# A change to a kernel

A Trainium2 kernel in raw Bass. Each change is traced through the code before it is run; then its result is given, and at the end why.

## The inputs

From the reference program:

~~~python
kernel_name = 'mk_xattn_ffn_d1_seqx_r8_828e6c'
~~~

The reference program's inputs, by name, type and shape:

~~~text
x: float32 [64, 128, 128]
ctx_768: float32 [64, 77, 96]
L0_xattn_q_w: float32 [128, 128]
L0_xattn_q_b: float32 [128]
L0_xattn_kv_w: float32 [96, 256]
L0_xattn_kv_b: float32 [256]
L0_xattn_proj_w: float32 [128, 128]
L0_xattn_proj_b: float32 [128]
L0_ffn_gamma: float32 [128]
L0_ffn_beta: float32 [128]
L0_ffn_router_w: float32 [8, 128]
L0_ffn_W1: float32 [8, 128, 512]
L0_ffn_W2: float32 [8, 512, 128]
~~~

## The kernel

This version passes the check below. Parts that the changes do not touch are left out, as marked.

~~~python
from contextlib import ExitStack
import concourse.bass as bass
from concourse import mybir
F = mybir.dt.float32
R = mybir.dt.float32r
U32 = mybir.dt.uint32
ALU = mybir.AluOpType
ACT = mybir.ActivationFunctionType
AX = mybir.AxisListType
NB, S, D = 64, 128, 128
CS, CD = 77, 96
H, HD = 16, 8
E, FF = 8, 512
# ... lines 14 to 20 stand in the diff
TC = 4 * S
KC = 4 * CS
SCALE = float(HD) ** -0.5
EPS = 1e-5
TEMP = 1.5
N_LDW, N_LDV, N_CV = 6 * 16, 13 * 16, 15
SLOTS = "SC0 Pv2 ST0 ON SC1 Pv3 ST1 MT SC2 ST2 PR Pu0 OT SC3 ST3 Pu1"
class Sems:
    def __init__(self, nc, ctx):
        self.nc, self.ctx, self.made = nc, ctx, {}
    def __getitem__(self, name):
        if name not in self.made:
            self.made[name] = self.ctx.enter_context(self.nc.semaphore("s_" + name))
        return self.made[name]
class Waiter:
    def __init__(self, eng, sems):
        self.eng, self.sems, self.met = eng, sems, {}
    def wait_ge(self, name, value):
        if value > self.met.get(name, 0):
            self.met[name] = value
            self.eng.wait_ge(self.sems[name], value)
def stage_order():
    at = lambda c, *names: [(n, c) for n in names] if 0 <= c < NC else []
    gap = lambda n: [None] * n
    def front(c0, i):
        c, n = c0 + 1, c0 + 2
        if i == 0:
            return at(c, "CT", "CH", "CL", "XT", "XP")
        if i == 1:
            return at(c, "KP", "QP", "KH") + at(n, "LX") + at(c, "KL", "QH", "QL") + [None]
        if i == 2:
            two = [("KG", c, 0), ("KG", c, 1), ("KG", c, 2), ("KG", c, 3), ("QG", c, 0), ("QG", c, 1)]
            return (two if 0 <= c < NC else []) + at(n, "A0", "A1", "A2") + (at(n, "WP") if n == 0 else [])
        two = [("QG", c, 2), ("QG", c, 3)]
        return (two if 0 <= c < NC else []) + at(c, "VP") + at(n, "XH")
    def norms(c):
        return (at(c, "B0", "B1", "B2") + gap(5) + at(c, "B3") + gap(9) + at(c, "C0", "C1", "C2") + gap(5) + at(c, "C3")
                + at(c, "XR") + gap(12) + at(c, "XS", "ZT") + gap(4) + at(c, "ZH", "ZL"))
    def router(c):
        return (at(c, "RT") + gap(6) + at(c, "LT") + gap(1) + at(c, "LS") + gap(2) + at(c, "LE") + gap(3)
                + [("TP", c, k) for k in range(13)] + gap(1) + at(c, "RK") + gap(2) + [("TP", c, k) for k in range(13, 17)])
# ... lines 62 to 68 stand in the diff
    def counted(c):
# ... lines 70 to 81 stand in the diff
        for steps in tails:
            put(steps.pop(0) if steps else None)
    ok = lambda b: 0 <= b < NB
    for t in range(-8, NB + 4):
        c0, i = divmod(t, 4)
        if i == 1 and 0 <= c0 - 2 < NC:
            tails[0] += norms(c0 - 2)
        if i == 1 and 0 <= c0 - 3 < NC:
            tails[1] += router(c0 - 3)
        if t >= 4 and t % 6 == 4 and t // 6 < E:
            put(("WL", t // 6))
        if t >= 5 and t % 6 in (5, 0) and (t - 5) // 6 < E:
            put(("WS", (t - 5) // 6, 0 if t % 6 == 5 else 1))
        near = front(c0, i)
        steps = []
        if t % 2 == 1 and ok(t + 1):
            put(("KD", (t + 1) // 2))
        if t % 2 == 0 and ok(t):
            steps.append(("QD", t // 2))
        of = {"SC": ("SC", t), "ST": ("ST", t - 2), "Pv": ("PV", t - 3), "Pu": ("PV", t - 2), "ON": ("ON", t - 4),
              "MT": ("MT", t - 1), "PR": ("PR", t - 4), "OT": ("OT", t - 3)}
        for s in SLOTS.split():
            name, b = of[s[:2]]
            if ok(b):
                steps.append((name, b, int(s[2:])) if s[2:] else (name, b))
        n = max(len(steps), 1)
        fed = 0
        for k in range(n):
            if k < len(steps):
                put(steps[k])
            while near and fed < len(near) * (k + 1) // n:
                put(near[fed])
                fed += 1
            go()
        for step in near[fed:]:
            put(step)
# ... lines 118 to 128 stand in the diff
def bank_uses(order):
    uses, taken, n, late = {}, [0, 0, 0], 0, False
    for step in order:
        late = late or step[0] == "BT"
        if step[0] in BANKED:
            k = 2 if late else n % 3
            uses[step] = (k, taken[k])
            taken[k] += 1
# ... lines 137 to 152 stand in the diff
            out.append(("BT", u + 1))
        k2 = k - LAG
        if 0 <= k2 < 4 * NBLK:
            u2, f2 = divmod(k2, 4)
# ... lines 157 to 178 stand in the diff
        sems = Sems(nc, st)
        def tile(ctx, name, shape, dt=F, n=1):
            ts = [ctx.enter_context(nc.sbuf_tensor(f"{name}_{i}" if n > 1 else name, shape, dt)) for i in range(n)]
            return ts[0] if n == 1 else ts
        xs = nc.dram_tensor("xs", (E * AREA + (E - 1) * BLK, ROW), F, kind="Internal").ap()
        wsd = nc.dram_tensor("wsd", (E, 4, 128, 512), F, kind="Internal").ap()
        ys = nc.dram_tensor("ys", (2 * NB * S + (2 * E - 1) * BLK, D), F, kind="Internal").ap()
        res = nc.dram_tensor("res", (NB, S, D), F, kind="Internal").ap()
        xn = tile(st, "xn", [128, TC], F, 2)
        tri = tile(st, "tri", [128, 128])
        ones = tile(st, "ones", [128, 128])
        tri24 = tile(st, "tri24", [128, 24, 24])
        places = tile(st, "places", [128, 9])
        p512, eoff = places[:, 0:1], places[:, 1:9]
        eo2 = tile(st, "eo2", [128, 25])
        tokf = tile(st, "tokf", [128, 4], F, 2)
        dst = tile(st, "dst", [128, 4, 8])
        ws = tile(st, "ws", [128, 4, 512], R)
        idf = tile(st, "idf", [128, 128])
        selr = tile(st, "selr", [128, 16, 128], R)
        rwh, rwl = tile(st, "rw", [128, 128], R, 2)
# ... lines 200 to 203 left out
        xTh, xTl = tile(st, "xTs", [128, TC], R, 2)
# ... lines 205 to 213 left out
        zh, zl = tile(st, "zs", [128, TC], R, 2)
# ... lines 215 to 244 left out
        tab = tile(st, "tab", [128, NBLK, 10])
        padi = tile(st, "padi", [128, 8], U32)
        offi = tile(st, "offi", [128, NBLK], U32)
        ebi = tile(st, "ebi", [128, NBLK], U32)
# ... lines 249 to 251 left out
        qwh, qwl = tile(sa, "qws", [128, 128], R, 2)
        kwh, kwl = tile(sa, "kws", [CD, 128], R, 2)
# ... lines 254 to 260 left out
        ch, cl = tile(sa, "cs", [CD, KC], R, 2)
        qf = tile(sa, "qf", [128, TC])
        qh, ql = tile(sa, "qs", [128, TC], R, 2)
        kf = tile(sa, "kf", [128, KC])
        kh, kl = tile(sa, "ks", [128, KC], R, 2)
        qc = tile(sa, "qc", [128, 4, 4, S], R, 2)
        kc = tile(sa, "kc", [128, 4, 4, CS], R, 2)
        qd = tile(sa, "qd", [128, 2, 4, 4, S], R, 2)
        kd = tile(sa, "kd", [128, 2, 4, 4, CS], R, 2)
        v9 = tile(sa, "v9", [CS, 4 * H, 9], F, 2)
        P = tile(sa, "P", [CS, 4 * S], F, 4)
        mx = tile(sa, "mx", [128, 16], F, 2)
        nm = tile(sa, "nm", [16, 128], R, 2)
        osb = tile(sa, "osb", [128, 4, 128], F, 2)
        rd = tile(sa, "rd", [128, 16], F, 2)
        on = tile(sa, "on", [128, 128], F, 2)
        wr = tile(sa, "wr", [128, 2, 512], F, 2)
        oT = tile(sa, "oT", [128, 128], F, 2)
        sa.close()
        sb = ExitStack()
        xb = [xb0] + tile(sb, "xb", [128, 4, ROW], F, 2)
        cum = cum1, tile(sb, "cum2", [128, 24, 24])
        xnb = tile(sb, "xnb", [128, TC], F, 2)
        gh, gl = tile(sb, "gh", [128, TC], R, 2), tile(sb, "gl", [128, TC], R, 2)
# ... lines 285 to 292 stand in the diff
        w4 = tile(sb, "w4", [128, 4, 2], F, NYO + 4)
        to = tile(sb, "to", [128, 4], U32, NYO + 4)
        rr = tile(sb, "rr", [128, NC, TC])
        y0, y1 = tile(sb, "y0", [128, TC], F, 4), tile(sb, "y1", [128, TC], F, 4)
        sb.close()
# ... lines 298 to 307 stand in the diff
        hid = ps + pT
        W2v = W2.rearrange("e (k p) d -> e p k d", p=128)
        lines = lambda a, c: a[TC * c:TC * (c + 1), :].rearrange("(p q) d -> p (q d)", p=128)
        rows_out = out.rearrange("b n d -> (b n) d")
        rows_res = res.rearrange("b n d -> (b n) d")
        def bank(*step):
            s, n = uses[step]
            return pm[s], f"pm{s}", n
        def freed(*step):
            s, n = uses[step]
            return f"pm{s}", n + 1
        qc_done = lambda c, g: freed("QG", c, g)
        kc_done = lambda c, g: freed("KG", c, g)
        block = st.enter_context(nc.Block())
        @block.sync
        def _(eng):
            w = Waiter(eng, sems)
            def load(dst, src, name):
                eng.dma_start(dst, src).then_inc(sems[name], 16)
            def x_load(c):
                load(xin[c % 4][:, :, :], x[4 * c:4 * c + 4].rearrange("b n d -> n b d"), f"lx{c % 4}")
            def c_load(c):
                load(cin[c % 3][:, :, :], ctx_in[4 * c:4 * c + 4].rearrange("b m d -> m b d"), f"lc{c % 3}")
            def LX(c):
# ... lines 332 to 339 left out
            def sel_load(g):
                w.wait_ge("c_sel", g - 1)
                load(stg[g % 2][:, :, :], sel[:, 4 * g - 8:4 * g - 4, :], f"ld_sel{g % 2}")
            def XT(c):
# ... lines 344 to 346 left out
            def KD(p):
# ... lines 348 to 351 left out
                if p >= 2:
                    w.wait_ge("S", 8 * (p - 1))
                for j in range(4):
                    load(kd[s][32 * j:32 * j + 32, :, :, j, :].rearrange("p i g m -> p (i g) m").bitcast(F),
                         kc[c % 2][32 * j:32 * j + 32, i:i + 2, :, :].rearrange("p i g m -> p (i g) m").bitcast(F), f"kd{s}")
            def QD(p):
# ... lines 358 to 363 left out
                for j in range(4):
                    load(qd[s][32 * j:32 * j + 32, :, :, j, :].rearrange("p i g m -> p (i g) m").bitcast(F),
                         qc[c % 2][32 * j:32 * j + 32, i:i + 2, :, :].rearrange("p i g m -> p (i g) m").bitcast(F), f"qd{s}")
            def MT(b):
                p = b // 2
                w.wait_ge(*freed("MT", b))
                w.wait_ge(f"qd{p % 2}", 64 * (p // 2 + 1))
                load(qd[p % 2][24:25, b % 2, :, :, :].rearrange("p g j n -> p (g j) n").bitcast(F), nm[b % 2][:, :].bitcast(F),
                     f"nm{b % 2}")
            def XS(c):
                w.wait_ge("xr", 4 * c + 4)
                load(res[4 * c:4 * c + 4].rearrange("b n d -> n b d"), xr[c % 2][:, :, :], f"sx{c % 2}")
            def WL(e_):
                s = e_ % 2
                w.wait_ge("wlo", 2 * (e_ - 1))
                load(wr[s][:, 0, :], W1[e_], f"wr{s}")
                load(wr[s][:, 1, :].rearrange("p (k d) -> p k d", k=4), W2v[e_], f"wr{s}")
            def WS(e_, k):
                if k:
                    w.wait_ge("wlo", 2 * e_ + 2)
                    load(wsd[e_].rearrange("a p w -> p a w"), ws[:, :, :].bitcast(F), "wst")
            def many(src, lo, hi, top):
                return list(nc.values_load_multi_w_load_instructions(src[0:1, lo:hi], engines=[mybir.EngineType.SP], min_val=0,
                                                                     max_val=top)[1])
            def PD():
                w.wait_ge("padi", 1)
                for at in many(padi, 0, E, E * AREA - BLK):
                    load(xs[bass.ds(at, BLK), :].rearrange("(p q) w -> p (q w)", p=128),
                         spare[0:BLK, :].rearrange("(p q) w -> p (q w)", p=128), "pads")
            at_row, at_exp = {}, {}
            def BX(u):
                if u not in at_row:
                    w.wait_ge("tab", 1 if u < K1 else 2)
                    top = min(u + 4, K1 if u < K1 else NBLK)
                    at_row.update(zip(range(u, top), many(offi, u, top, E * AREA + (E - 2) * BLK)))
                    at_exp.update(zip(range(u, top), many(ebi, u, top, E - 1)))
                    for s in range(2):
                        w.wait_ge(f"sw{s}", 128 * ((NC - 2 - s) // 2 if u < K1 else NC // 2))
                    if u >= K1:
                        w.wait_ge("pads", 16 * (E + 1))
                if u == 1:
                    w.wait_ge(*freed("PR", NB - 1))
                w.wait_ge("bT", u - 2)
                w.wait_ge("w8", u - 2)
                load(flat(xb[u % 3]), xs[bass.ds(at_row[u], BLK), :].rearrange("(p q) w -> p (q w)", p=128), f"xb{u % 3}")
# ... lines 409 to 429 stand in the diff
                load(y1[k][:, :], lines(ys[NB * S:2 * NB * S], c), f"cb{k}")
            x_load(0)
            load(idf[:, :], ident, "ld_id")
            c_load(0)
            for dst, src in ((wst[:, 0, :], qw), (wst[0:CD, 1, :], kw), (wst[:, 2, 0:8], rwT), (cols[:, 0:1], qb),
                             (cols[:, 1:2], kb), (cols[:, 4:5], one24)):
                load(dst, src, "ld_w")
            for g in range(2):
                load(stg[g][:, :, :], sel[:, 8 + 4 * g:12 + 4 * g, :], f"ld_sel{g}")
            for dst, src in ((vwf[:, :], vw), (pwf[:, :], pw), (vbb[:, :], vb), (pbb[:, :], pb), (cols[:, 2:3], gam),
                             (cols[:, 3:4], bet), (iot[:, :, :], iota), (tri[:, :], cst[:, 0:128]),
                             (flat(tri24), cst[:, 128:704]), (places[:, :], cst[:, 704:713]),
                             (eo2[:, :], cst[:, 713:738]), (pair[0][:, 1, :], cst[:, 738:754]), (pair[1][:, 1, :], cst[:, 738:763])):
                load(dst, src, "ld_v")
# ... lines 444 to 450 stand in the diff
            for k in range(4):
                w.wait_ge(f"so{k}", 16 * (NC // 4))
        @block.tensor
        def _(eng):
            w = Waiter(eng, sems)
            def three(dst, wh, wl, xh_, xl, name):
                eng.matmul(dst, wl, xh_, start=True, stop=False)
                eng.matmul(dst, wh, xh_, start=False, stop=False)
                eng.matmul(dst, wh, xl, start=False, stop=True).then_inc(sems[name], 1)
            def XT(c):
                w.wait_ge("ld_id", 16)
                w.wait_ge("xh", 4 * c + 4)
                t, s, n = bank("XT", c)
                w.wait_ge(s, n)
                for i in range(4):
                    ins = eng.transpose(t[:, i * 128:(i + 1) * 128], xh[c % 2][:, i, :], idf[:, :])
                ins.then_inc(sems["xT"], 1)
            def QP(c):
                w.wait_ge("c_lo", 3)
                w.wait_ge(*freed("XT", c))
                t, s, n = bank("QP", c)
                w.wait_ge(s, n)
                three(t[:, :], qwh[:, :], qwl[:, :], xTh[:, :], xTl[:, :], "q")
# ... lines 474 to 481 left out
            def KP(c):
# ... lines 483 to 485 left out
                three(t[:, 0:KC], kwh[:, :], kwl[:, :], ch[:, :], cl[:, :], "k")
# ... lines 487 to 509 left out
            def SC(b, g):
# ... lines 511 to 514 left out
                eng.matmul(ps[k % 2][:, 0:KC], qc[c % 2][:, i, g, :], kd[p % 2][:, b % 2, g, :, :], start=True,
                           stop=True).then_inc(sems["S"], 1)
            def MT(b):
                w.wait_ge("mx", 4 * b + 4)
                t, s, n = bank("MT", b)
# ... lines 520 to 527 left out
            def PV(b, g):
# ... lines 529 to 534 left out
                for j in range(4):
                    ins = eng.matmul(po[32 * j:32 * j + 9, g * 128:(g + 1) * 128], v9[c % 2][:, i * H + 4 * g + j, :],
                                     P[k % 4][:, j * S:(j + 1) * S], start=True, stop=True)
# ... lines 538 to 562 left out
            def RT(c):
                w.wait_ge("zl", c + 1)
                t, s, n = bank("RT", c)
                w.wait_ge(s, n)
                three(t[:, :], rwh[:, :], rwl[:, :], zh[:, :], zl[:, :], "rt")
            def LT(c):
                w.wait_ge(*freed("RT", c))
# ... lines 570 to 581 left out
                ins = eng.matmul(t[:, 0:8], ones[:, :], tsum[c % 2][:, :], start=False, stop=True)
                if c in COUNTED:
                    w.wait_ge("tsum", c + 2)
                    ins = eng.matmul(t[:, 8:16], ones[:, :], tsum[(c + 1) % 2][:, :], start=True, stop=True)
                ins.then_inc(sems["rk"], 1)
            def TM(k):
                w.wait_ge("ta", 13 if k == 1 else 31)
                t, s, n = bank("TM", k)
                w.wait_ge(s, n)
                m = 10 * (K1 if k == 1 else NBLK - K1)
                eng.matmul(t[:, 0:m], ones[:, :], flat(diag)[:, 0:m], start=True, stop=True).then_inc(sems["tm"], 1)
            def BT(u):
                w.wait_ge(f"xb{u % 3}", 16 * (u // 3 + 1))
                w.wait_ge("pm1", before[1])
                w.wait_ge("xnb", u)
                w.wait_ge("yo", min(u - 2, K1))
                for q in range(4):
                    ins = eng.transpose(pm[1][:, q * 128:(q + 1) * 128], xb[u % 3][:, q, 0:128], idf[:, :])
# ... lines 600 to 613 stand in the diff
                    w.wait_ge("osb", NB)
                if f == 0:
# ... lines 616 to 624 stand in the diff
                    w.wait_ge("xnb", u + 3)
                else:
                    w.wait_ge("pm2", taken_a[2])
                    w.wait_ge("yo", u)
                for q in range(4):
                    ins = eng.transpose(pm[1 if u < K1 else 2][:, q * 128:(q + 1) * 128], yT[u % 2][:, q * 128:(q + 1) * 128], idf[:, :])
                ins.then_inc(sems["yX"], 1)
            w.wait_ge("c_v", N_CV)
            stages = {"XT": XT, "QP": QP, "CT": CT, "KP": KP, "QG": QG, "KG": KG, "VP": VP, "SC": SC, "MT": MT, "ST": ST, "PV": PV,
                      "OT": OT, "ON": ON, "PR": PR, "ZT": ZT, "RT": RT, "LT": LT, "RK": RK, "TM": TM, "BT": BT, "M1": M1, "M2": M2,
                      "YT": YT}
            for name, *at in order:
                if name in stages:
                    stages[name](*at)
        @block.scalar
        def _(eng):
            w = Waiter(eng, sems)
            def sel_copy(g):
                w.wait_ge(f"ld_sel{g % 2}", 16 * (g // 2 + 1))
                eng.copy(selr[:, (4 * g + 8) % 16:(4 * g + 8) % 16 + 4, :], stg[g % 2][:, :, :]).then_inc(sems["c_sel"], 1)
            def XT(c):
                t, s, _ = bank("XT", c)
                w.wait_ge("xT", c + 1)
                w.wait_ge("q", c)
                eng.copy(xTh[:, :], t[:, :]).then_inc(sems["xTh"], 1)
# ... lines 650 to 652 left out
            def QP(c):
                t, s, _ = bank("QP", c)
# ... lines 655 to 658 left out
            def CT(c):
                t, s, _ = bank("CT", c)
# ... lines 661 to 663 left out
                eng.copy(cf[c % 2][:, :], t[0:CD, 0:KC]).then_inc(sems[s], 1)
            def KP(c):
                t, s, _ = bank("KP", c)
# ... lines 667 to 672 left out
            def QG(c, g):
                if g % 2 == 0:
                    return
                t, s, _ = bank("QG", c, g)
                w.wait_ge("qc", 4 * c + g + 1)
                if c >= 2:
                    w.wait_ge("S", 16 * (c - 1))
                    for p in (2 * c - 4, 2 * c - 3):
                        w.wait_ge(f"qd{p % 2}", 64 * (p // 2 + 1))
                eng.copy(qc[c % 2][:, :, g, :], t[:, :].rearrange("p (i n) -> p i n", i=4)).then_inc(sems[s], 1)
            def KG(c, g):
                t, s, _ = bank("KG", c, g)
# ... lines 685 to 691 left out
            def MT(b):
                t, s, _ = bank("MT", b)
# ... lines 694 to 696 left out
                eng.copy(nm[b % 2][:, :], t[0:16, 0:128]).then_inc(sems[s], 1)
# ... lines 698 to 702 left out
            def PV(b, g):
# ... lines 704 to 708 left out
                eng.copy(osb[b % 2][:, :, :], po[:, :]).then_inc(sems["osb"], 1)
            def ON(b):
                t, s, _ = bank("ON", b)
                w.wait_ge("onT", b + 1)
                w.wait_ge("pr", b - 1)
                eng.copy(oT[b % 2][:, :], t[:, 0:128]).then_inc(sems[s], 1)
            def ZT(c):
                t, s, _ = bank("ZT", c)
# ... lines 717 to 721 left out
            def RT(c):
                t, s, _ = bank("RT", c)
                w.wait_ge("rt", c + 1)
                w.wait_ge("lT", c)
                eng.copy(lg[:, :], t[0:8, :]).then_inc(sems[s], 1)
            def LE(c):
                w.wait_ge(*freed("LT", c))
                eng.activation(sm[c % 2][:, 1, :, :], sm[c % 2][:, 0, :, :], ACT.Exp, scale=1.0 / TEMP).then_inc(sems["r2"], 1)
            def WS(e_, k):
                s = e_ % 2
                w.wait_ge(f"wr{s}", 32 * (e_ // 2 + 1))
                w.wait_ge("wst", 16 * e_)
                eng.copy(ws[:, 2 * k, :], wr[s][:, k, :]).then_inc(sems["whi"], 1)
            def BT(u):
                w.wait_ge(*freed("PR", NB - 1))
                w.wait_ge("bT", u + 1)
                w.wait_ge("gl", u - 1)
                eng.activation(xnb[u % 2][:, :], pm[1][:, :], ACT.Identity, bias=cols[:, 3:4], scale=cols[:, 2:3]).then_inc(sems["xnb"], 1)
            def M1(u, f):
                k = 4 * u + f
                t = hid[k % 4]
                w.wait_ge("M1", k + 1)
                w.wait_ge("sl", k - 2)
# ... lines 745 to 755 stand in the diff
        @block.vector
        def _(eng):
            w = Waiter(eng, sems)
            def stats(c, k, src, *i4):
                if c >= 1:
                    w.wait_ge(f"mv{k}", 4 * c)
                for i in i4:
                    eng.bn_stats(bst[:, k, i, :], src[:, i, :]).then_inc(sems[f"bst{k}"], 1)
            def aggr(c, k):
                w.wait_ge(f"bst{k}", 4 * c + 4)
                if c >= 2:
                    w.wait_ge(f"rs{k}", c - 1)
                    w.wait_ge(f"nm_{k}", c - 1)
                for i in range(4):
                    eng.bn_aggr(mv[c % 2][:, k, i, :], bst[:, k, i, :]).then_inc(sems[f"mv{k}"], 1)
            def A0(c):
                w.wait_ge(f"lx{c % 4}", 16 * (c // 4 + 1))
# ... lines 773 to 790 left out
            def XT(c):
                t, s, _ = bank("XT", c)
# ... lines 793 to 805 left out
            def CL(c):
                w.wait_ge("ch", c + 1)
                eng.tensor_tensor(cl[:, :], cf[c % 2][:, :], ch[:, :].bitcast(F), ALU.subtract).then_inc(sems["cl"], 1)
# ... lines 809 to 815 left out
            def QG(c, g):
                if g % 2:
                    return
                t, s, _ = bank("QG", c, g)
                w.wait_ge("qc", 4 * c + g + 1)
                if c >= 2:
                    w.wait_ge("S", 16 * (c - 1))
# ... lines 823 to 825 left out
            def VP(c):
                t, s, _ = bank("VP", c)
# ... lines 828 to 838 left out
            def SC(b, g):
                k = 4 * b + g
                w.wait_ge("S", k + 1)
# ... lines 842 to 844 left out
            def OT(b):
                t, s, _ = bank("OT", b)
# ... lines 847 to 855 left out
            def PR(b):
                c, i = b // 4, b % 4
                t, s, _ = bank("PR", b)
# ... lines 859 to 898 left out
            def TP(c, k):
# ... lines 900 to 904 left out
                elif k == 1:
                    ready(c, "r3")
                    eng.reciprocal(r[:, 2, :], r[:, 1, :]).then_inc(sems["router"], 1)
                elif k == 2:
# ... lines 909 to 911 left out
                elif k in (3, 4):
# ... lines 913 to 915 left out
                elif k in (5, 6):
# ... lines 917 to 919 left out
                elif k == 7:
                    ready(c, "r7")
                    eng.tensor_copy(if8[b][:, :, :], i8[b][:, :, :]).then_inc(sems["router"], 1)
                elif k == 8:
# ... lines 924 to 928 left out
                elif k == 9:
# ... lines 930 to 932 left out
                elif k == 10:
# ... lines 934 to 940 left out
                    eng.scalar_tensor_tensor(dst[:, :, :], oh[b][:, 1, :, :], float(NB * S),
                                             tokf[b][:, :].unsqueeze(2).to_broadcast([128, 4, 8]), ALU.mult,
                                             ALU.add).then_inc(sems["router"], 1)
                elif k == 11:
# ... lines 945 to 950 left out
                elif k == 12:
# ... lines 952 to 954 left out
                elif k == 13:
                    t, s, _ = bank("RK", c)
# ... lines 957 to 959 left out
                    if c == NC - 1:
# ... lines 961 to 963 left out
                elif k == 14:
# ... lines 965 to 967 left out
                elif k == 15:
# ... lines 969 to 974 left out
            def WS(e_, k):
                s = e_ % 2
                w.wait_ge("whi", 2 * e_ + k + 1)
                eng.tensor_tensor(ws[:, 2 * k + 1, :], wr[s][:, k, :], ws[:, 2 * k, :].bitcast(F),
                                  ALU.subtract).then_inc(sems["wlo"], 1)
            def TN(i, j):
# ... lines 981 to 985 left out
                elif j == 1:
# ... lines 987 to 992 left out
            def TA(k, j):
                x_ = k - 1
                n, m, nb = (16, 16, K1) if k == 1 else (24, 25, NBLK - K1)
                w.wait_ge("ta", 18 * x_ + j)
                step = lambda ins: ins.then_inc(sems["ta"], 1)
                if j == 0:
# ... lines 999 to 1003 left out
                    else:
                        step(eng.tensor_scalar(line[1][:, 1:2], p512[:, :], float(K1 * BLK), None, ALU.add))
                elif j == 1:
                    step(eng.tensor_tensor(segs[x_][:, :], span[x_][:, 8:8 + n], span[x_][:, 0:n], ALU.subtract))
                elif j == 2:
                    step(eng.tensor_tensor(cum[x_][:, :, :], tri24[:, 0:n, 0:n], segs[x_][:, :].unsqueeze(1).to_broadcast([128, n, n]),
                                           ALU.mult))
                elif j == 3:
                    step(eng.tensor_reduce(upto[x_][:, 1:n + 1], cum[x_][:, :, :], AX.X, ALU.add))
                elif j == 4:
                    step(eng.tensor_scalar(past[x_][:, 1:n + 1], upto[x_][:, 1:n + 1], p512[:, 0:1], None, ALU.is_le))
                elif j == 5:
# ... lines 1016 to 1018 left out
                elif j == 6:
# ... lines 1020 to 1022 left out
                elif j == 7:
                    step(eng.tensor_tensor(hot[x_][:, :], past[x_][:, 0:m], past[x_][:, 1:m + 1], ALU.subtract))
                elif j == 8:
                    step(eng.tensor_tensor(both[x_][:, :, :], pair[x_][:, :, :], hot[x_][:, :].unsqueeze(1).to_broadcast([128, 2, m]),
                                           ALU.mult))
                elif j == 9:
                    step(eng.tensor_reduce(line[x_][:, 0:2], both[x_][:, :, :], AX.X, ALU.add))
                elif j == 10:
                    step(eng.tensor_tensor(line[x_][:, 0:1], line[x_][:, 0:1], p512[:, :], ALU.add))
                elif j == 11:
                    step(eng.tensor_scalar(line[x_][:, 2:10], iot[:, 0, :], line[x_][:, 1:2], None, ALU.is_equal))
                elif j == 12:
                    step(eng.tensor_tensor(diag[:, 0:nb, :], line[x_][:, :].unsqueeze(1).to_broadcast([128, nb, 10]),
                                           idf[:, 0:nb].unsqueeze(2).to_broadcast([128, nb, 10]), ALU.mult))
                elif j == 13:
                    step(eng.tensor_scalar(left[:, 0, :], upto[0][:, 0:16], -1.0, float(K1 * BLK), ALU.mult, ALU.add))
                elif j == 14:
                    step(eng.scalar_tensor_tensor(left[:, 1, :], left[:, 0, :], 0.0, segs[0][:, :], ALU.max, ALU.min))
                elif j == 15:
                    step(eng.tensor_tensor(span[1][:, 0:8], left[:, 1, 0:8], left[:, 1, 8:16], ALU.add))
                elif j == 16:
# ... lines 1044 to 1046 left out
            def TE(k):
                t, s, _ = bank("TM", k)
                lo, hi = (0, K1) if k == 1 else (K1, NBLK)
# ... lines 1050 to 1054 left out
            def BT(u):
# ... lines 1056 to 1058 left out
                w.wait_ge(*freed("TM", 1 if u < K1 else 2))
                w.wait_ge("w4", u)
                eng.tensor_tensor(w8[:, :, :, :], xb[u % 3][:, :, 128:144].rearrange("p q (a e) -> p q a e", a=2),
                                  tab[:, u, 2:10].unsqueeze(1).unsqueeze(1).to_broadcast([128, 4, 2, 8]), ALU.mult).then_inc(sems["w8"], 1)
                w.wait_ge("xnb", u + 1)
                w.wait_ge("M1", 4 * (u - 1))
                eng.tensor_copy(gh[s][:, :], xnb[s][:, :]).then_inc(sems["gh"], 1)
                w.wait_ge("gh", u + 1)
                eng.tensor_tensor(gl[s][:, :], xnb[s][:, :], gh[s][:, :].bitcast(F), ALU.subtract).then_inc(sems["gl"], 1)
                w.wait_ge("w8", u + 1)
                if u >= NYO + 4:
                    w.wait_ge(f"ys{(u - 4) % NYO}", 64 * ((u - 4) // NYO))
                eng.tensor_reduce(w4[u % (NYO + 4)][:, :, :].rearrange("p q a -> p (q a)"), w8[:, :, :, :].rearrange("p q a e -> p (q a) e"),
                                  AX.X, ALU.add).then_inc(sems["w4"], 1)
                w.wait_ge("w4", u + 1)
                eng.tensor_copy(to[u % (NYO + 4)][:, :], w4[u % (NYO + 4)][:, :, 1]).then_inc(sems["to"], 1)
            def M1(u, f):
                k = 4 * u + f
                w.wait_ge("sf", k + 1)
                w.wait_ge("sh", k + 1)
# ... lines 1079 to 1084 stand in the diff
                eng.tensor_copy(yT[s][:, :], (pm[0], po)[s][:, :]).then_inc(sems["yT"], 1)
            def YT(u):
                s = u % 2
                w.wait_ge("yX", u + 1)
                w.wait_ge("w4", u + 1)
                if u >= NYO:
# ... lines 1091 to 1101 stand in the diff
            eng.memset(nhalf[:, :], -0.5).then_inc(sems["c_v"], 1)
            for i in range(2):
                eng.memset(v9[i][:, :, :], 1.0).then_inc(sems["c_v"], 1)
                eng.memset(osb[i][:, :, :], 0.0).then_inc(sems["c_v"], 1)
            eng.memset(ones[:, :], 1.0).then_inc(sems["c_v"], 1)
            eng.memset(msk[:, 0:2, :], 0.0).then_inc(sems["c_v"], 1)
            eng.memset(msum[:, 0:2, :], 0.0).then_inc(sems["c_v"], 1)
            eng.memset(mcum[:, 0, :], 0.0).then_inc(sems["c_v"], 1)
            for i in range(2):
                eng.memset(past[i][:, 0:1], 1.0).then_inc(sems["c_v"], 1)
                eng.memset(upto[i][:, 0:1], 0.0).then_inc(sems["c_v"], 1)
            eng.memset(past[1][:, 25:26], 0.0).then_inc(sems["c_v"], 1)
            eng.memset(span[0][:, 0:8], 0.0).then_inc(sems["c_v"], 1)
            w.wait_ge("ld_v", N_LDV)
            eng.tensor_scalar(tsum[0][:, :], eoff[:, :], 1.0 / 128, None, ALU.mult).then_inc(sems["tsum"], 1)
# ... lines 1117 to 1123 stand in the diff
        @block.gpsimd
        def _(eng):
            w = Waiter(eng, sems)
            def clear(i):
                eng.memset(kd[i][:, :, :, :, :].bitcast(F), 0.0).then_inc(sems["c_kd"], 1)
                eng.memset(qd[i][:, :, :, :, :].bitcast(F), 0.0).then_inc(sems["c_qd"], 1)
            def moments(c, k):
                b = c % 2
                w.wait_ge("c_v", N_CV)
                w.wait_ge(f"mv{k}", 4 * c + 4)
                eng.tensor_scalar(ve[b][:, k, :], mv[b][:, k, :, 1], EPS, None, ALU.add).then_inc(sems[f"ve{k}"], 1)
                eng.tensor_scalar(ng[b][:, k, :], mv[b][:, k, :, 0], -1.0, None, ALU.mult).then_inc(sems[f"nm_{k}"], 1)
                w.wait_ge(f"ve{k}", c + 1)
                eng.tensor_tensor(rs[b][:, k, :], ve[b][:, k, :], nhalf[:, :], ALU.pow).then_inc(sems[f"rs{k}"], 1)
            def apply(c, k, dst, src, name):
                b = c % 2
                w.wait_ge(f"rs{k}", c + 1)
                for i in range(4):
# ... lines 1142 to 1157 left out
            def B3(c):
                w.wait_ge("c_lo", 3)
                if c >= 2:
                    w.wait_ge("xr", 4 * (c - 1))
                    w.wait_ge("bst2", 4 * (c - 1))
                apply(c, 1, hh[c % 2], x1[c % 3], "hh")
            def C2(c):
                moments(c, 2)
            def C3(c):
                w.wait_ge("zT", c - 1)
                if c >= 2:
                    w.wait_ge(f"sw{c % 2}", 128 * (c // 2))
                apply(c, 2, zz[c % 2][:, :, 0:128], hh[c % 2], "zz")
            def XR(c):
                w.wait_ge("hh", 4 * c + 4)
                w.wait_ge("c_sel", 4)
                if c >= 2:
# ... lines 1175 to 1194 stand in the diff
                if name in stages:
                    stages[name](*at)
def _selectors():
    import numpy as np
    sel = np.zeros((128, 16, 128), np.float32)
    for kind, parts in enumerate(((0, 2), (1,), (0, 1), (2,))):
        for g in range(4):
            for j in range(4):
                for d in range(HD):
                    for p in parts:
                        sel[(4 * g + j) * HD + d, 4 * kind + g, 32 * j + 8 * p + d] = 1.0
    return sel
def _constants():
    import numpy as np
    tri = np.triu(np.ones((128, 128), np.float32), 1)
    line = np.arange(128, dtype=np.float32).reshape(128, 1)
    tri24 = np.tril(np.ones((24, 24), np.float32)).reshape(1, 576)
    off = np.arange(E, dtype=np.float32) * AREA
    rows = np.concatenate([tri24[0], [0.0], off, off, off, off, [E * AREA], np.tile(np.arange(E), 3), [E - 1]]).astype(np.float32)
    out = np.concatenate([tri, np.broadcast_to(rows, (128, len(rows)))], axis=1)
    out[:, 704:705] = line * BLK
    return out
def _tokens():
    import numpy as np
    own = np.arange(128).reshape(128, 1) + S * np.arange(4).reshape(1, 4)
    return own.astype(np.float32)
def _spare_rows():
    import numpy as np
    rows = np.zeros((E, BLK, ROW), np.float32)
    line = np.arange(BLK).reshape(BLK, 1)
    rows[0, :, 136:144] = 2 * NB * S + BLK * np.arange(E).reshape(1, E) + line
    for k in range(1, E):
        rows[k, :, 136:144] = 2 * NB * S + BLK * (E - 1 + k) + line
    return rows.reshape(E * BLK, ROW)
def kernel(**inputs):
# ... lines 1230 to 1234 left out
    rows = lambda a, n: np.broadcast_to(a.reshape(1, 128), (n, 128))
# ... lines 1236 to 1238 left out
    args = [
        ("x", i["x"]), ("ctx", i["ctx_768"]), ("qw", i["L0_xattn_q_w"]), ("qb", col(i["L0_xattn_q_b"])),
        ("kw", i["L0_xattn_kv_w"][:, 0:128]), ("kb", col(i["L0_xattn_kv_b"][0:128])),
        ("vw", i["L0_xattn_kv_w"][:, 128:256]), ("vb", rows(i["L0_xattn_kv_b"][128:256], CS)),
        ("pw", i["L0_xattn_proj_w"]), ("pb", rows(i["L0_xattn_proj_b"], 128)),
# ... lines 1244 to 1249 left out
    for name, a in args:
        a = np.ascontiguousarray(a)
        arrays[f"in_{name}"] = a
        aps.append(nc.dram_tensor(f"in_{name}", a.shape, mybir.dt.from_np(a.dtype), kind="ExternalInput").ap())
    o = nc.dram_tensor("out_0", (NB, S, D), F, kind="ExternalOutput").ap()
    xattn_moe(nc, *aps, o)
    r = run_bass_kernel_spmd(nc, [arrays], core_ids=[0])
    return r.results[0]["out_0"]
~~~

## The check

Each version is built for the chip and then run in the instruction-level simulator with its race detector on. The run must end, and the outputs must be finite and agree with the reference within bounds. A version can fail by a data race, a semaphore race, a deadlock, NaN or inf, wrong values, a read of memory that it has not written, or a refusal by the build. The simulator fills memory that was never written with NaN and refuses most reads of bytes that still belong to an earlier tile. The race detector takes semaphore waits and drains, with what follows from them, as order. Queue order serves between TensorE's matmuls and transposes, except in the row-tile case below; on another engine it does not order a compute instruction's write after an earlier compute instruction's read, whatever the distance. It also counts as data races, when nothing orders them, two engines on one PSUM bank and 32-partition quadrant, reads included; two matmuls from different row tiles of one tiling mode into one bank and quadrant; and two Pool instructions in which different Q7 cores both read or both write the same 16 partitions, the cores being counted from each operand's start partition. A wait on an engine's compute instruction covers its earlier compute instructions. Most reads of SBUF or PSUM bytes last written under another tensor's name are refused, padding included.

## Change 1, to the kernel above

~~~diff
--- before.py
+++ after.py
@@ -14,7 +14,7 @@
 BLK = 512
 NBLK = (2 * NB * S + E * (BLK - 1)) // BLK
 AREA = NB * S + BLK
-K1 = 14
+K1 = 18
 NYO = 8
 ROW = 144
 NC = NB // 4
@@ -62,7 +62,7 @@
     def rows(c):
         out = []
         for j in range(8):
-            out += [("SW", c, j)] + gap(5 if c < NC - 4 else 2 if c < NC - 2 else 0)
+            out += [("SW", c, j)] + gap(5 if c < NC - 4 else 2)
         return out
     def table(k):
         return ([("TA", k, j) for j in range(13)] + gap(3) + [("TM", k), ("TE", k)] + [("TA", k, j) for j in range(13, 18) if k == 1])
@@ -70,12 +70,16 @@
         i = COUNTED.index(c)
         return ([("PD",)] if c == NC - 1 else []) + [("TN", i, j) for j in range(3)] + {NC - 4: table(1), NC - 1: table(2)}.get(c, [])
     tails = [[], [], [], []]
-    out = []
+    out, blocks = [], False
+    scatters = []
     def put(step):
         if step:
             out.append(step)
             if step[:1] == ("TP",) and step[2] == 16:
-                tails[2] += gap(3) + rows(step[1])
+                if blocks:
+                    scatters.extend(("SW", step[1], j) for j in range(8))
+                else:
+                    tails[2] += gap(3) + rows(step[1])
             if step[:1] == ("TP",) and step[2] == 13 and step[1] in COUNTED:
                 tails[3] += counted(step[1])
     def go():
@@ -118,11 +122,27 @@
     tails[1] += gap(max(len(tails[0]) - len(tails[1]), 0) + 3) + router(NC - 2)
     tails[0] += norms(NC - 1)
     tails[1] += gap(max(len(tails[0]) - len(tails[1]), 0) + 5) + router(NC - 1)
+    blocks = True
+    scatters += [step for step in tails[2] if step]
+    tails[2] = []
+    results = []
     for step in expert_steps():
         put(step)
         if step[0] in ("M1", "M2"):
             go()
             go()
+        if step[0] == "YT":
+            results += [("SA", step[1], q) for q in range(4)]
+        if step[0] == "M1":
+            late = len(results) > 4 and step[1] >= K1 and step[2] == 3
+            for _ in range(2 if late else 1):
+                if scatters:
+                    put(scatters.pop(0))
+                elif results and step[1] >= 2 + results[0][1]:
+                    put(results.pop(0))
+        if step[0] == "YT" and step[1] == NBLK - 1:
+            for step in results:
+                put(step)
     return out
 COUNTED = (7, 11, 12, 15)
 BANKED = ("XT", "QP", "CT", "KP", "QG", "KG", "VP", "MT", "OT", "ON", "PR", "ZT", "RT", "LT", "RK", "TM")
@@ -137,16 +157,17 @@
             n += 1
     return uses, taken
 LAG = 3
+FIRST_SUM = 28
 def expert_steps():
-    out = [("BX", 0), ("BW1", 0), ("BW2", 0), ("BW1", 1), ("BW2", 1), ("BX", 1), ("BX", 2), ("BT", 0)]
-    rest, sent = list(range(NC)), 0
-    summed = {31: [0], 32: [1], 33: [2], 34: [3], 35: [4], 36: [5], 37: [6, 8], 38: [7, 9]}
+    out = [("BX", 0), ("BW1", 0), ("BW2", 0), ("BX", 1), ("BW1", 1), ("BW2", 1), ("BX", 2), ("BW1", 2), ("BW2", 2), ("BT", 0)]
+    rest = list(range(NC))
+    loaded = added = 0
     for k in range(4 * NBLK + LAG + 4):
         u, f = divmod(k, 4)
         if u < NBLK:
             out.append(("M1", u, f))
-            if f == 3 and u + 2 < NBLK:
-                out.append(("BW1", u + 2))
+            if f == 3 and u + 3 < NBLK:
+                out.append(("BW1", u + 3))
         if f == 0 and 0 <= u - 2 < NBLK:
             out.append(("YT", u - 2))
         if f == 1 and u + 1 < NBLK:
@@ -157,22 +178,22 @@
             out.append(("M2", u2, f2))
             if f2 == 3:
                 out.append(("YC", u2))
-                if u2 + 2 < NBLK:
-                    out.append(("BW2", u2 + 2))
-        if f == 1:
-            for _ in range(0 if u < 6 else 2 if u in (13, 17, 21, 25) else 1):
-                if sent < min(u - 1, NBLK):
-                    out.append(("SA", sent))
-                    sent += 1
-            if u >= 2 and rest:
-                out.append(("RL", rest.pop(0)))
+                if u2 + 3 < NBLK:
+                    out.append(("BW2", u2 + 3))
+        if f == 1 and u >= 2 and rest:
+            out.append(("RL", rest.pop(0)))
         if f == 2 and u + 3 < NBLK:
             out.append(("BX", u + 3))
-        if f == 3:
-            out += [("CB", j, c) for j, c in enumerate(sum(summed.values(), [])) if c in summed.get(u, [])]
-    done = sum(summed.values(), [])
-    out += [("SA", u) for u in range(sent, NBLK)]
-    return out + [("CB", j, c) for j, c in enumerate(done + list(range(len(done), NC))) if j >= len(done)]
+        if f == 3 and FIRST_SUM <= u < NBLK:
+            if loaded > added:
+                out.append(("CA", added))
+                added += 1
+            out.append(("CL", loaded))
+            loaded += 1
+    for c in range(loaded, NC):
+        out.append(("CL", c))
+        out.append(("CA", c - 1))
+    return out + [("CA", NC - 1)]
 def xattn_moe(nc, x, ctx_in, qw, qb, kw, kb, vw, vb, pw, pb, gam, bet, rwT, W1, W2, ident, sel, one24, iota, cst, tok, spare, out):
     st = ExitStack()
     with st:
@@ -285,8 +306,8 @@
         sf = tile(sb, "sf", [128, TC], F, 3)
         sh = tile(sb, "sh", [128, TC], R, 6)
         sl = tile(sb, "sl", [128, TC], R, 6)
-        w1 = ws[:, 0:2, :], tile(sb, "w1o", [128, 2, 512], R)[:, :, :]
-        w2 = ws[:, 2:4, :], tile(sb, "w2o", [128, 2, 512], R)[:, :, :]
+        w1 = [ws[:, 0:2, :]] + [t[:, :, :] for t in tile(sb, "w1o", [128, 2, 512], R, 2)]
+        w2 = [ws[:, 2:4, :]] + [t[:, :, :] for t in tile(sb, "w2o", [128, 2, 512], R, 2)]
         yT = tile(sb, "yT", [128, TC], F, 2)
         yo = tile(sb, "yo", [128, 4, 128], F, NYO)
         w8 = tile(sb, "w8", [128, 4, 2, 8], F)
@@ -298,10 +319,11 @@
         pt = lambda name, n: [st.enter_context(nc.psum_tensor(f"{name}{i}", [128, 512], F)) for i in range(n)]
         pm, ps, pT, po = pt("pm", 3), pt("ps", 2), pt("pt", 2), pt("po", 1)[0]
         order = stage_order()
-        scored, n = {}, 0
+        scored, layered, n, m = {}, {}, 0, 0
         for step in order:
             n += step[0] == "SC"
-            scored[step] = n
+            m += step[0] == "M1"
+            scored[step], layered[step] = n, m
         uses, taken_a = bank_uses(order)
         before = bank_uses(order[:order.index(("BT", 0))])[1]
         flat = lambda t: t[:, :, :].rearrange("p a b -> p (a b)")
@@ -409,21 +431,21 @@
             def BW1(u):
                 w.wait_ge("wst", 16 * E)
                 w.wait_ge("wlo", 2 * E)
-                w.wait_ge("M1", 4 * (u - 1))
+                w.wait_ge("M1", 4 * (u - 2))
                 if u == 1:
                     w.wait_ge(*freed("PR", NB - 1))
-                load(w1[u % 2].bitcast(F), wsd[bass.ds(at_exp[u], 1), 0:2].rearrange("e a p w -> p (e a) w"), f"w1{u % 2}")
+                load(w1[u % 3].bitcast(F), wsd[bass.ds(at_exp[u], 1), 0:2].rearrange("e a p w -> p (e a) w"), f"w1{u % 3}")
             def BW2(u):
-                w.wait_ge("M2", 4 * (u - 1))
-                load(w2[u % 2].bitcast(F), wsd[bass.ds(at_exp[u], 1), 2:4].rearrange("e a p w -> p (e a) w"), f"w2{u % 2}")
+                w.wait_ge("M2", 4 * (u - 2))
+                load(w2[u % 3].bitcast(F), wsd[bass.ds(at_exp[u], 1), 2:4].rearrange("e a p w -> p (e a) w"), f"w2{u % 3}")
             def RL(c):
                 w.wait_ge(*freed("PR", NB - 1))
                 w.wait_ge(f"sx{c % 2}", 16 * (c // 2 + 1))
                 load(rr[:, c, :], lines(rows_res, c), "rr")
-            def CB(j, c):
-                k = j % 4
-                w.wait_ge(f"so{k}", 16 * (j // 4))
-                last = K1 + 13 if c < 8 else K1 + 18 if c < 12 else NBLK - 1
+            def CL(c):
+                k = c % 4
+                w.wait_ge(f"so{k}", 16 * (c // 4))
+                last = K1 + 7 if c < 8 else K1 + 12 if c < 12 else NBLK - 1
                 for s in range(NYO):
                     w.wait_ge(f"ys{s}", 64 * ((last - s) // NYO + 1))
                 load(y0[k][:, :], lines(ys[0:NB * S], c), f"cb{k}")
@@ -444,7 +466,7 @@
             load(tokf[0][:, :], tok, "ld_t")
             load(xs[E * AREA:, :].rearrange("(p q) w -> p (q w)", q=4), spare[BLK:, :].rearrange("(p q) w -> p (q w)", q=4), "pads")
             w.wait_ge("ld_t", 16)
-            stages = {"LX": LX, "XT": XT, "KD": KD, "QD": QD, "MT": MT, "XS": XS, "WL": WL, "WS": WS, "PD": PD, "BX": BX, "BW1": BW1, "BW2": BW2, "RL": RL, "CB": CB}
+            stages = {"LX": LX, "XT": XT, "KD": KD, "QD": QD, "MT": MT, "XS": XS, "WL": WL, "WS": WS, "PD": PD, "BX": BX, "BW1": BW1, "BW2": BW2, "RL": RL, "CL": CL}
             for name, *at in order:
                 if name in stages:
                     stages[name](*at)
@@ -600,14 +622,14 @@
                 ins.then_inc(sems["bT"], 1)
             def M1(u, f):
                 k = 4 * u + f
-                w.wait_ge(f"w1{u % 2}", 16 * (u // 2 + 1))
+                w.wait_ge(f"w1{u % 3}", 16 * (u // 3 + 1))
                 w.wait_ge("gl", u + 1)
                 w.wait_ge("sh", k - 3)
                 fs = slice(f * 128, (f + 1) * 128)
-                three(hid[k % 4][:, :], w1[u % 2][:, 0, fs], w1[u % 2][:, 1, fs], gh[u % 2][:, :], gl[u % 2][:, :], "M1")
+                three(hid[k % 4][:, :], w1[u % 3][:, 0, fs], w1[u % 3][:, 1, fs], gh[u % 2][:, :], gl[u % 2][:, :], "M1")
             def M2(u, f):
                 k = 4 * u + f
-                w.wait_ge(f"w2{u % 2}", 16 * (u // 2 + 1))
+                w.wait_ge(f"w2{u % 3}", 16 * (u // 3 + 1))
                 w.wait_ge("sl", k + 1)
                 if k == 0:
                     w.wait_ge("pm0", before[0])
@@ -616,9 +638,9 @@
                     w.wait_ge("yT", u - 1)
                 t = (pm[0], po)[u % 2]
                 fs = slice(f * 128, (f + 1) * 128)
-                eng.matmul(t[:, :], w2[u % 2][:, 1, fs], sh[k % 6][:, :], start=(f == 0), stop=False)
-                eng.matmul(t[:, :], w2[u % 2][:, 0, fs], sh[k % 6][:, :], start=False, stop=False)
-                eng.matmul(t[:, :], w2[u % 2][:, 0, fs], sl[k % 6][:, :], start=False, stop=(f == 3)).then_inc(sems["M2"], 1)
+                eng.matmul(t[:, :], w2[u % 3][:, 1, fs], sh[k % 6][:, :], start=(f == 0), stop=False)
+                eng.matmul(t[:, :], w2[u % 3][:, 0, fs], sh[k % 6][:, :], start=False, stop=False)
+                eng.matmul(t[:, :], w2[u % 3][:, 0, fs], sl[k % 6][:, :], start=False, stop=(f == 3)).then_inc(sems["M2"], 1)
             def YT(u):
                 w.wait_ge("yT", u + 1)
                 if u < K1:
@@ -745,11 +767,18 @@
                 eng.activation(sf[k % 3][:, :], t[:, :], ACT.Silu).then_inc(sems["sf"], 1)
                 w.wait_ge("M2", k - 5)
                 eng.activation(sh[k % 6][:, :], t[:, :], ACT.Silu).then_inc(sems["sh"], 1)
-            def CB(j, c):
-                w.wait_ge("yr", j + 1)
-                eng.dma_start(lines(rows_out, c), y0[j % 4][:, :]).then_inc(sems[f"so{j % 4}"], 16)
+            def YC(u):
+                if u < FIRST_SUM:
+                    return
+                w.wait_ge("yT", u)
+                w.wait_ge("M2", 4 * u + 4)
+                w.wait_ge("yX", u - 1)
+                eng.copy(yT[u % 2][:, :], (pm[0], po)[u % 2][:, :]).then_inc(sems["yT"], 1)
+            def CA(c):
+                w.wait_ge("yr", c + 1)
+                eng.dma_start(lines(rows_out, c), y0[c % 4][:, :]).then_inc(sems[f"so{c % 4}"], 16)
             stages = {"XT": XT, "QP": QP, "CT": CT, "KP": KP, "QG": QG, "KG": KG, "MT": MT, "ST": ST, "PV": PV, "ON": ON, "ZT": ZT,
-                      "RT": RT, "LE": LE, "WS": WS, "BT": BT, "M1": M1, "CB": CB}
+                      "RT": RT, "LE": LE, "WS": WS, "BT": BT, "M1": M1, "YC": YC, "CA": CA}
             for name, *at in order:
                 if name in stages:
                     stages[name](*at)
@@ -1079,6 +1108,8 @@
                 w.wait_ge("M2", k - 5)
                 eng.tensor_tensor(sl[k % 6][:, :], sf[k % 3][:, :], sh[k % 6][:, :].bitcast(F), ALU.subtract).then_inc(sems["sl"], 1)
             def YC(u):
+                if u >= FIRST_SUM:
+                    return
                 s = u % 2
                 w.wait_ge("M2", 4 * u + 4)
                 w.wait_ge("yX", u - 1)
@@ -1091,11 +1122,11 @@
                     w.wait_ge(f"ys{u % NYO}", 64 * (u // NYO))
                 eng.tensor_tensor(yo[u % NYO][:, :, :], pm[1 if u < K1 else 2][:, :].rearrange("p (q d) -> p q d", q=4),
                                   w4[u % (NYO + 4)][:, :, 0:1].to_broadcast([128, 4, 128]), ALU.mult).then_inc(sems["yo"], 1)
-            def CB(j, c):
-                k = j % 4
-                w.wait_ge(f"cb{k}", 32 * (j // 4 + 1))
+            def CA(c):
+                k = c % 4
+                w.wait_ge(f"cb{k}", 32 * (c // 4 + 1))
                 eng.tensor_tensor(y1[k][:, :], y1[k][:, :], y0[k][:, :], ALU.add).then_inc(sems["ya"], 1)
-                w.wait_ge("ya", j + 1)
+                w.wait_ge("ya", c + 1)
                 w.wait_ge("rr", 16 * NC)
                 eng.tensor_tensor(y0[k][:, :], y1[k][:, :], rr[:, c, :], ALU.add).then_inc(sems["yr"], 1)
             eng.memset(po[:, :], 0.0).then_inc(sems["c_v"], 1)
@@ -1117,7 +1148,7 @@
             stages = {"A0": A0, "A1": A1, "A2": A2, "WP": WP, "XT": XT, "QH": QH, "QL": QL, "CH": CH, "CL": CL, "KH": KH, "KL": KL,
                       "QG": QG, "VP": VP, "SC": SC, "OT": OT, "PR": PR, "B0": B0, "B1": B1, "B2": B2, "C0": C0, "C1": C1, "C2": C2,
                       "ZH": ZH, "ZL": ZL, "LT": LT, "LS": LS, "TP": TP, "WS": WS, "TN": TN, "TA": TA, "TE": TE, "BT": BT, "M1": M1,
-                      "YC": YC, "YT": YT, "CB": CB}
+                      "YC": YC, "YT": YT, "CA": CA}
             for name, *at in order:
                 if name in stages:
                     stages[name](*at)
@@ -1175,20 +1206,23 @@
                     w.wait_ge(f"sx{c % 2}", 16 * (c // 2))
                 for i in range(4):
                     eng.tensor_tensor(xr[c % 2][:, i, :], x1[c % 3][:, i, :], hh[c % 2][:, i, :], ALU.add).then_inc(sems["xr"], 1)
+            def pace(*step):
+                w.wait_ge("S", scored[step])
+                w.wait_ge("M1", layered[step])
             def SW(c, j):
                 b = c % 2
-                w.wait_ge("S", scored[("SW", c, j)])
+                pace("SW", c, j)
                 w.wait_ge("idx", c + 1)
                 w.wait_ge("wd", 2 * c + 2)
                 w.wait_ge("zz", 4 * c + 4)
                 at = bass.IndirectOffsetOnAxis(ap=idx[b][:, j:j + 1], axis=0)
                 eng.indirect_dma_start(out=xs, out_offset=at, in_=zz[b][:, j % 4, :], in_offset=None).then_inc(sems[f"sw{b}"], 16)
-            def SA(u):
+            def SA(u, q):
+                pace("SA", u, q)
                 w.wait_ge("yo", u + 1)
                 w.wait_ge("to", u + 1)
-                for q in range(4):
-                    at = bass.IndirectOffsetOnAxis(ap=to[u % (NYO + 4)][:, q:q + 1], axis=0)
-                    eng.indirect_dma_start(out=ys, out_offset=at, in_=yo[u % NYO][:, q, :], in_offset=None).then_inc(sems[f"ys{u % NYO}"], 16)
+                at = bass.IndirectOffsetOnAxis(ap=to[u % (NYO + 4)][:, q:q + 1], axis=0)
+                eng.indirect_dma_start(out=ys, out_offset=at, in_=yo[u % NYO][:, q, :], in_offset=None).then_inc(sems[f"ys{u % NYO}"], 16)
             clear(0)
             stages = {"A2": A2, "XH": XH, "XP": XP, "B2": B2, "B3": B3, "C2": C2, "C3": C3, "XR": XR, "SW": SW, "SA": SA}
             for name, *at in order:
~~~

### Trace

1. Hunks, in the diff's order.
- `K1` 14 → 18. The gap in `rows` becomes 2 for chunks 14 and 15.
- `stage_order`: `scatters` and `results` queues place `SW` and per-quarter `SA` steps after M1 steps.
- `expert_steps`: weights are prefetched three blocks ahead. `CB` is replaced by `("CL", loaded)` and `("CA", added)` from `FIRST_SUM = 28`.
- `w1` and `w2` have three buffers. `layered` counts M1 steps.
- SP: `BW1`, `BW2` use `u % 3`; `CB` is renamed `CL`, with `last` K1+7 and K1+12. The SP `stages` dict gains `"CL": CL`.
- PE: `u % 3` for the weights.
- ACT: `YC` for u ≥ 28, and `CA`. DVE: `YC` returns for u ≥ 28, and `CA` replaces `CB`.
- Pool: `pace`, and `SA(u, q)`.

2. Weight rotation. BW1(3) writes slot 0 and waits `M1 >= 4*(3-2) = 4`, so block 0 has been read. A middle trip, BW1(20), writes slot 2 and waits 72, which covers block 17. The last, BW1(38), waits 144, which covers block 35. The reader waits `16*(u//3+1)`: 16 for u = 2, 208 for u = 38. BW2 has the same form on `M2`. `at_exp[u]` is filled by BX(u) at the latest, placed at k = 4u-10, ahead of BW1(u) at 4u-9 and BW2(u) at 4u-6. The rotation is sound.

3. New storage. The additions are one `w1o` and one `w2o`, 4096 bytes each per partition. Many tile lines are left out, so the total cannot be formed. Is the overlaid space free? BX(1) waits `freed("PR", NB - 1)` on SP before BW1(1) and BW1(2), which is the end of attention.

4. Do the paced scatters hold back BX(0)? It needs chunks 0 to 12. Router(12) enters at t = 61 and ends on its 37th `go`, in t = 63. The last SW(12) needs 25 more, and falls in t = 65. It is ahead of `blocks = True` and has an M1 count of 0. Closed.

5. `yo` reuse. Router(13) has 19 entries left after t = 67 and ends at M1 k = 6. The SW steps occupy k = 6..13, 19..26 and 31..38. Result pops by k are then about k-29. YT(u), at k = 4u+8, needs 4(u-7) pops and has 4u-21. The wait `ys{u % NYO}` can be met.

6. `YC` on two engines. DVE raises `yT` to 28. ACT's YC(28) waits `yT >= 28`, `M2 >= 116` and `yX >= 27`, then evacuates pm0. YC(29) waits 29. The increments are chained, and the copy is a legal PSUM read with an SBUF write.

7. Forward waits in the new sum stage. The SP step `("CL", 0)` emitted at u = 28, k = 115 needs SA(25,3), the 104th pop. With the late extras that pop comes at k = 121 and paces on M1 = 122. DVE and ACT stop at CA(0), k = 119, with `sh` and `sl` at 120. M1 at k = 121 needs only `sh >= 118`, and BX(31), BW1(31) and BW2(30) precede the SP stop. Taken alone, this occurrence would be released.

8. New names against the existing step names. `CA` is emitted only by `expert_steps`. Is `CL` also free? In `stage_order`, `front` has
`if i == 0: return at(c, "CT", "CH", "CL", "XT", "XP")`.
`at` yields `(n, c)`, so the attention front already emits `("CL", 0)`, `("CL", 1)`, … up to `("CL", 15)`. On DVE that name is the low-part split: `eng.tensor_tensor(cl[:, :], cf[c % 2][:, :], ch[:, :].bitcast(F), ALU.subtract)`, and the DVE dict has `"CL": CL`.

9. What SP does with it. The dispatcher is `for name, *at in order: if name in stages: stages[name](*at)`. Before the change the SP dict had no `CL`, so these steps were skipped there. It now has one. At t = -4, `divmod` gives c0 = -1, i = 0, so c = 0 and `("CL", 0)` is in the order. SP calls its new `CL(0)` in the first front.

10. The waits met there. `so0 >= 0` emits nothing. For c = 0, `last = K1 + 7 = 25`. With s = 0 the wait is `ys0 >= 64*((25-0)//8+1) = 256`. The printed increments of `ys0` are the 16 of each Pool `SA(u, q)` with u % 8 = 0, so 256 needs blocks 0, 8, 16 and 24. Each SA waits `yo >= u + 1`.

11. Can any SA run while SP stands there? `yo` needs YT, hence M2 and M1. M1(0,0) waits `w10 >= 16`, raised by SP's BW1(0), and BT(0) waits `xb0`, raised by SP's BX(0). Both stand far later in SP's own instruction stream. A wait is executed in that stream, so nothing behind it is issued. The cycle is SP CL(0) → SA(0) → M1(0) → BW1(0) → SP. No initial increment of `ys` exists in the printed start-up code.

12. Is there an escape? `Waiter` drops a wait only if its value is 0 or less or a value at least as large was already met for that name. The first call has `met = {}` for `ys0`, so 256 is emitted. The prologue issues first loads before the loop, but nothing toward the expert stage. Attention also starves: SP loads such as KD(0), which feed SC's matmuls, come after t = -4 in the order.

13. The collision works the other way too. The late `("CL", loaded)` steps make DVE run its old split again, with `w.wait_ge("ch", c + 1)` and a write to `cl`, whose `sa` space is now under `sb` tiles. Those would be misplaced writes, but execution cannot reach them.

14. Weighing. Weight rotation, pacing and the moved YC hold on the printed lines. The unformed space total is only a possibility. The stop at SP's first `CL(0)` holds on every schedule and comes before any expert work. The forecast is a deadlock on `ys0`, from the reused step name `CL`.

Verdict before the run: it deadlocks (chance of passing: 3 in 100).

### Result

The version deadlocked.

~~~text
DeadlockException: Deadlock detected!
simulate(): machine quiescent with 30 timeline(s) still parked — deadlock:
  core 0 I-11173: parked on SemWait { wait: SyncWait { sync_type: semaphore, id: 123, ant_name: Some("s_pm0"), wait_mode: sem_ge_imm, wait_value: Some(2), wait_reg: None }, receive_overhead_ns: 7 }
  core 0 I-15488: parked on SemWait { wait: SyncWait { sync_type: semaphore, id: 214, ant_name: Some("s_mv0"), wait_mode: sem_ge_imm, wait_value: Some(8), wait_reg: None }, receive_overhead_ns: 35 }
[cut]
~~~

## Trying a fix

Step 9 found it: SP runs the attention front's `("CL", 0)` as the new sum load. The printed entries, `s_pm0` at 2 and `s_mv0` at 8, are later attention waits starved behind SP; step 10's `ys0` wait likely lies in the cut part. The late steps need a name no dictionary shares.

~~~diff
--- before.py
+++ after.py
@@ -189,8 +189,8 @@
                 out.append(("CA", added))
                 added += 1
-            out.append(("CL", loaded))
+            out.append(("CB", loaded))
             loaded += 1
     for c in range(loaded, NC):
-        out.append(("CL", c))
+        out.append(("CB", c))
         out.append(("CA", c - 1))
     return out + [("CA", NC - 1)]
@@ -467,5 +467,5 @@
             load(xs[E * AREA:, :].rearrange("(p q) w -> p (q w)", q=4), spare[BLK:, :].rearrange("(p q) w -> p (q w)", q=4), "pads")
             w.wait_ge("ld_t", 16)
-            stages = {"LX": LX, "XT": XT, "KD": KD, "QD": QD, "MT": MT, "XS": XS, "WL": WL, "WS": WS, "PD": PD, "BX": BX, "BW1": BW1, "BW2": BW2, "RL": RL, "CL": CL}
+            stages = {"LX": LX, "XT": XT, "KD": KD, "QD": QD, "MT": MT, "XS": XS, "WL": WL, "WS": WS, "PD": PD, "BX": BX, "BW1": BW1, "BW2": BW2, "RL": RL, "CB": CL}
             for name, *at in order:
                 if name in stages:
~~~

`CB` is free since the change removed it, so SP skips the front's `CL` and DVE skips the sum loads. `CB` 0 to 15 still precede their `CA`. The failed version reached simulation, so its storage was accepted and this patch adds none. The risk is a fault that the early stop hid: the scatter pacing, or the shortened limits `K1 + 7` and `K1 + 12`, whose token coverage rests partly on left-out table lines. A pass is more likely than not. Chance of passing: 77 in 100.

The patched version passed the check.

The pass confirms that the reused name was the fault, and the check met no fault of another cause behind it; the patched version was not run on a chip. The patch cures it and gives up nothing of the change. The two late emitters and the SP key were tested together, so none is proven alone. That both printed waits are starved attention waits is stated flatly but rests partly on left-out lines. SP's function is still named `CL`, which is harmless.

## Why change 1 failed

The deciding rule comes from the code: every engine walks one shared `order` and picks its work by bare name, with no mark for the stage that emitted a step. Before the change the late steps were called `CB`, and SP's dict had no `CL`, so SP passed over attention's `CL` steps. A chip would be harmed too: the cycle is in the instruction streams, and the Trainium skill's page on debugging hangs lists unsatisfiable semaphore waits as a cause.

The trace in hindsight. The forecast was right. Steps 8 to 11 decided it.

Step 4 is false in "needs 25 more, and falls in t = 65". The first of the 25 entries is popped in the 37th `go` itself, so 24 more suffice. The counts 16, 17, 16 and 12 put `go` 61 at the end of t = 64.

Step 12 is false in "nothing toward the expert stage". The prologue does load spare rows into `xs` under `pads`, though this raises no `ys`.

The failing version had already been built and was being simulated, which settles the doubt over space in step 3. The patched version's pass bears out the release in step 7. The second fault, step 13's late DVE split, is absent there.

To carry over. When a change adds or renames steps in an order that every engine dispatches by bare name, search all emitters and all engines' stage dicts for that name, and work out at which positions each engine would now run it.
